# A change to a kernel

A Trainium2 kernel in raw Bass. Each change is traced through the code before it is run; then its result is given, and at the end why.

## The inputs

From the reference program:

~~~python
kernel_name = 'mk_gnn_preln_d1_gnn_r64_586c95'
~~~

The reference program's inputs, by name, type and shape:

~~~text
x: float32 [100000, 160]
src: int32 [25000]
dst: int32 [25000]
edge_attr_3: float32 [25000, 3]
edge_attr_64: float32 [25000, 64]
L0_gnn_W_skip0: float32 [64, 96]
L0_gnn_W_skip1: float32 [32, 32]
L0_gnn_W_nl0: float32 [64, 64]
L0_gnn_W_nl1: float32 [32, 32]
L0_gnn_W_fc1: float32 [64, 64]
L0_gnn_W_fc2: float32 [64, 224]
L0_gnn_W_out_s: float32 [96, 96]
L0_gnn_W_out_v: float32 [128, 32]
~~~

## The kernel

This version passes the check below. Parts that the changes do not touch are left out, as marked.

~~~python
from contextlib import ExitStack
import concourse.bass as bass
from concourse import mybir
ALU = mybir.AluOpType
ACT = mybir.ActivationFunctionType
F32 = mybir.dt.float32
F16 = mybir.dt.float16
BF16 = mybir.dt.bfloat16
I32 = mybir.dt.int32
AX_X = mybir.AxisListType.X
P = 128
EPS = 1e-5
def gnn_layer(nc, x, src, dst, edge_vec, edge_feat_t, w_skip0, w_skip1, w_nl0, w_nl1,
              w_fc1, w_fc2, w_out_s, w_out_v, out):
    N, F = x.shape
    S = w_skip0.shape[0]
    V = w_skip1.shape[0]
    SG = w_skip0.shape[1]
    W = w_fc2.shape[1]
    Z = SG + 3 * V
    assert (S, V, F, SG, W) == (64, 32, 160, 96, 224)
    ET, NT = src.shape
    GE = 4
    NG = NT // GE
    EF = w_fc1.shape[0]
    assert NT % GE == 0
    G = 8
    MN = P * G
    NM = -(-N // MN)
    LAST_P = (N - (NM - 1) * MN) // G
    assert N % G == 0
    BPM = G // 2
    NB = NM * BPM
    CAP = P // 2
    BR, BLOCK, BATCH = 20, 10, 5
    W_EVEN, W_ODD, SHARE, ROUND = 2.0 ** 4, 2.0 ** -12, 2.0 ** 16, 1.5 * 2.0 ** 23
    assert NT % BR == 0 and BR == 2 * BLOCK and BLOCK * ET < 2048 and ET * NT < 2 ** 15
    MW = 200
    LOCAL, NODE = Z, Z + 1
    TU = SG + 6 * V
    TS = 256
    messages = nc.dram_tensor("messages", (1 + ET * NT, MW), F32).ap()
    with ExitStack() as ctx:
        def sb(name, shape, dt=F32):
            return ctx.enter_context(nc.sbuf_tensor(name, shape, dt))
        def sem(name):
            return ctx.enter_context(nc.semaphore(name))
        ident = sb("ident", [P, P])
        tri_before = sb("tri_before", [ET, ET], F16)
        tri_rest = sb("tri_rest", [ET, ET], F16)
# ... lines 51 to 89 left out
        most_i = sb("most_i", [ET, 1], I32)
        wsk_a = sb("wsk_a", [P, SG + 2 * V])
        wsk_z = sb("wsk_z", [P, 4 * V])
        wnl_a = sb("wnl_a", [P, S + 2 * V])
        wnl_z = sb("wnl_z", [P, 4 * V])
        wfc1 = sb("wfc1", [2 * EF, 2 * EF])
        wfc2 = sb("wfc2", [2 * EF, W])
        wo_s = sb("wo_s", [S + V, SG])
        wo_v = sb("wo_v", [P, 2 * V])
        wo_u = sb("wo_u", [P, 2 * V])
# ... lines 100 to 102 left out
        both = sb("both", [ET, 2, BATCH])
# ... lines 104 to 108 left out
        D = 4
# ... lines 110 to 113 left out
        U, XU = 4, 8
        LV = 16
        SEED = 1597463007.0
        xb = sb("xb", [P, XU, G, F])
        n_stat = sb("n_stat", [P, 2, U * G, 6])
        n_sum = sb("n_sum", [P, 2, 5, U * G])
        n_seed = sb("n_seed", [P, 2, U * G], I32)
        n_step = sb("n_step", [P, 2, 2, U * G])
        n_rstd = sb("n_rstd", [P, 2, U * G])
        n_bias = sb("n_bias", [P, 2, U * G])
        nn = sb("nn", [P, 2, 2, F, 4])
        with ExitStack() as msg_ctx:
            def sb_msg(name, shape, dt=F32):
                return msg_ctx.enter_context(nc.sbuf_tensor(name, shape, dt))
            dst_g = sb_msg("dst_g", [P, D, GE], I32)
            xg = sb_msg("xg", [P, D, GE, F])
            ef = sb_msg("ef", [2 * EF, 2, 2 * ET])
            e_stat = sb_msg("e_stat", [ET, D, GE, 6])
            e_sum = sb_msg("e_sum", [ET, D, 5, GE])
            e_rstd = sb_msg("e_rstd", [ET, D, GE])
            e_bias = sb_msg("e_bias", [ET, D, GE])
            hn = sb_msg("hn", [ET, 2, F, GE])
            ht = sb_msg("ht", [P, 2, GE * ET])
            hz = sb_msg("hz", [P, 2, ET])
            hid = sb_msg("hid", [2 * EF, 2 * ET])
            w_sb = sb_msg("w_sb", [ET, 2, GE, W])
            tp = sb_msg("tp", [ET, 2, GE, 2 * TU])
            xvh = sb_msg("xvh", [ET, GE, 3, V])
            dot = sb_msg("dot", [ET, 2, GE, V])
            w4xv = sb_msg("w4xv", [ET, GE, 3, V])
            cr_a = sb_msg("cr_a", [ET, GE, 3, V])
            cr_b = sb_msg("cr_b", [ET, GE, 3, V])
            tpt = sb_msg("tpt", [P, 2, 3 * ET])
        RC = 10
        NC = NT // RC
        CREDIT = 2 * RC
        again = sb("again", [ET, 2, RC, MW])
        rel = sb("rel", [ET, 2, RC])
        macro_base = sb("macro_base", [ET, 1])
        iota_key = sb("iota_key", [ET, MN])
        key_hot = sb("key_hot", [ET, 2, MN])
        slot_m = sb("slot_m", [P, U, BPM], I32)
        mg = sb("mg", [P, U, BPM, MW])
        hot = sb("hot", [P, 2, BPM, P])
        nt_a = sb("nt_a", [P, 2, 4 * P])
        nt_z = sb("nt_z", [P, 2, P])
        sg = sb("sg", [P, 2, 4, V])
        ob = sb("ob", [P, U, G, F])
        s_in = sem("s_in")
        s_pad = sem("s_pad")
        s_w = sem("s_w")
        s_clr = sem("s_clr")
        s_const = sem("s_const")
        s_gp_steps = sem("s_gp_steps")
        s_dve_steps = sem("s_dve_steps")
        s_tab = sem("s_tab")
        s_sqrt = sem("s_sqrt")
        s_wready = sem("s_wready")
        s_row0 = sem("s_row0")
        s_held = sem("s_held")
        b_hot = sem("b_hot")
        b_pre = sem("b_pre")
        b_rank = sem("b_rank")
        b_off = sem("b_off")
        b_slot = sem("b_slot")
        b_split = sem("b_split")
        b_share = sem("b_share")
        b_dec = sem("b_dec")
        b_empty = sem("b_empty")
        b_const = sem("b_const")
        b_tab = sem("b_tab")
        b_rows_sb = sem("b_rows_sb")
        b_most = sem("b_most")
        b_fin = sem("b_fin")
        b_free = sem("b_free")
        b_last = sem("b_last")
        b_table = sem("b_table")
        e_idx = sem("e_idx")
        e_x = [sem(f"e_x{b}") for b in range(D)]
        e_f = [sem("e_f0"), sem("e_f1")]
        e_dot = sem("e_dot")
        e_cross = sem("e_cross")
        e_hu = sem("e_hu")
        e_fix = sem("e_fix")
        e_sums = sem("e_sums")
        e_var = sem("e_var")
        e_pw = sem("e_pw")
        e_ln = sem("e_ln")
        e_norm = sem("e_norm")
        e_t = sem("e_t")
        e_ht = sem("e_ht")
        e_h1 = sem("e_h1")
        e_hid = sem("e_hid")
        e_w = sem("e_w")
        e_wsb = sem("e_wsb")
        e_xs = sem("e_xs")
        e_px = sem("e_px")
        e_w4xv = sem("e_w4xv")
        e_gp = sem("e_gp")
        e_tp = sem("e_tp")
        e_tt = sem("e_tt")
        e_ttsb = sem("e_ttsb")
        e_m = sem("e_m")
        e_msb = sem("e_msb")
        e_st = [sem("e_st0"), sem("e_st1")]
        class Nodes:
            def __init__(self, name):
                self.x = [sem(f"{name}_x{u}") for u in range(XU)]
                self.idx = sem(f"{name}_idx")
                self.g = [sem(f"{name}_g{u}") for u in range(U)]
                self.root = sem(f"{name}_root")
                self.ln = sem(f"{name}_ln")
                self.norm = sem(f"{name}_norm")
                self.norm_d = sem(f"{name}_norm_d")
                self.t = sem(f"{name}_t")
                self.ht = sem(f"{name}_ht")
                self.hot = sem(f"{name}_hot")
                self.z = sem(f"{name}_z")
                self.sg = sem(f"{name}_sg")
                self.fs = sem(f"{name}_fs")
                self.mul = sem(f"{name}_mul")
                self.res = sem(f"{name}_res")
                self.st = [sem(f"{name}_st{u}") for u in range(U)]
        FIRST, SECOND, OPEN, ROUNDS = "first", "second", "open", "rounds"
        main = Nodes("n")
        redo = Nodes("r")
        r_iota = sem("r_iota")
        r_key = sem("r_key")
        r_m = [sem("r_m0"), sem("r_m1")]
        r_rel = sem("r_rel")
        r_base = sem("r_base")
        r_used = sem("r_used")
        weight_loads = [(wfc2[0:EF, :], w_fc2), (wfc2[EF:2 * EF, :], w_fc2)]
        for j in range(2):
            part = slice(EF * j, EF * j + EF)
            weight_loads.append((wfc1[part, part], w_fc1))
        weight_loads += [(wo_s[:, :], w_out_s), (wo_u[S:2 * S, V:2 * V], w_out_v[0:S, :]),
                         (wo_u[0:2 * V, 0:V], w_out_v[S:S + 2 * V, :]),
                         (wsk_a[0:S, 0:SG], w_skip0), (wnl_a[0:S, 0:S], w_nl0)]
        for j in range(2):
            weight_loads.append((wo_v[2 * V * j:2 * V * j + 2 * V, V * j:V * j + V], w_out_v[S:S + 2 * V, :]))
            rows = slice(S + V * j, S + V * j + V)
            weight_loads += [(wsk_a[rows, SG + V * j:SG + V * j + V], w_skip1),
                             (wnl_a[rows, S + V * j:S + V * j + V], w_nl1)]
        for j in range(4):
            cols = slice(V * j, V * j + V)
            weight_loads += [(wsk_z[j:P:4, cols], w_skip1), (wnl_z[j:P:4, cols], w_nl1)]
        def wait(eng, s, value):
            if not (isinstance(value, int) and value <= 0):
                eng.wait_ge(s, value)
        def earlier(q, b, depth, per):
            return q // depth * per if isinstance(q, int) else (q - b) * (per // depth)
        def edge_tiles(eng, body):
            def round_b(q):
                for k in range(BR):
                    body(q * BR + k, k, q)
            round_b(0)
            with eng.Fori(1, NT // BR - 1) as q:
                round_b(q)
            round_b(NT // BR - 1)
        def tile_exists(t):
            return not isinstance(t, int) or 0 <= t < NT
        def groups(eng, body):
            loops = (NG - 3 - D) // D
            for q in range(D):
                body(q, q % D)
            with eng.Fori(0, loops) as r:
                for b in range(D):
                    body(D * r + (D + b), b)
            for q in range(D * (loops + 1), NG + 3):
                body(q, q % D)
        def within(q):
            return not isinstance(q, int) or 0 <= q < NG
        def chunks(eng, body):
            with eng.Fori(0, NC // 2) as r:
                body(2 * r, 0)
                body(2 * r + 1, 1)
        def macros(eng, body):
            full = (NM - 4 - XU) // XU
            for i in range(XU):
                body(i, i % XU)
            with eng.Fori(0, full) as r:
                for u in range(XU):
                    body(XU * r + (XU + u), u)
            for i in range(XU + XU * full, NM):
                body(i, i % XU)
        def macro_exists(i):
            return not isinstance(i, int) or 0 <= i < NM
        with ExitStack() as psum_ctx:
            def ps(name, shape, dt=F32):
                return psum_ctx.enter_context(nc.psum_tensor(name, shape, dt))
            bank = [ps(f"bank{i}", [P, 1024]) for i in range(4)]
            p_cnt = [bank[0][0:ET, 512 * j:512 * j + NB] for j in range(2)]
            p_tab = [bank[1][:, 0:NB], bank[2][:, 0:NB]]
            p_t = bank[0][:, 0:GE * ET]
            p_h = p_t[:, 0:2 * ET]
            p_tz = bank[0][:, 512:512 + ET]
            p_w = bank[1][0:ET, :].rearrange("p (t c) -> p t c", c=TS)[:, :, 0:W]
            p_x = bank[2][0:ET, :].rearrange("p (t c) -> p t c", c=TS)[:, :, 0:F]
            p_xs = p_x[:, :, 0:S]
            p_xv = p_x[:, :, S:F].rearrange("p t (i k) -> p t i k", i=3)
            p_m = bank[3][0:ET, 0:2 * (V + Z)].rearrange("p (t c) -> p t c", c=V + Z)
            p_tt = bank[3][:, 512:512 + 3 * ET]
            q_t = [bank[0][:, 0:512], bank[0][:, 512:1024]]
            q_tz = [bank[1][:, 0:P], bank[1][:, 512:512 + P]]
            q_z = [bank[2 + h][:, :].rearrange("p (t c) -> p t c", c=TS) for h in range(2)]
            block = psum_ctx.enter_context(nc.Block())
            @block.sync
            def _(sp):
                sp.dma_start(src_i[:], src).then_inc(s_in, 16)
                sp.dma_start(vec[:], edge_vec).then_inc(s_in, 16)
                sp.wait_ge(s_pad, 1)
                sp.dma_start(dst_i[0:ET, :], dst).then_inc(s_in, 16)
                sp.wait_ge(s_clr, 1)
                for to, of in weight_loads:
                    sp.dma_start(to, of).then_inc(s_w, 16)
                sp.dma_start(messages[0:1, :], row0[:, :]).then_inc(s_row0, 16)
                def store_msgs(p, b):
                    sp.wait_ge(e_fix, p + 1)
                    rows = messages[bass.ds(p * (GE * ET) + 1, GE * ET), :]
                    sp.dma_start(rows.rearrange("(t p) c -> p t c", p=ET), msg[:, b, :, 0:MW]).then_inc(e_st[b], 16)
                def load_f(q, c):
                    wait(sp, e_h1, q - 1)
                    sp.dma_start(ef[:, c, :], edge_feat_t[bass.ds(q * (2 * EF), 2 * EF), :]).then_inc(e_f[c], 16)
                load_f(0, 0)
                def round_e(q, b):
                    if within(q + 1):
                        load_f(q + 1, 1 - b % 2)
                    if within(q - 3):
                        store_msgs(q - 3, 1 - b % 2)
                def nodes(n, every, parts=(FIRST, SECOND, OPEN, ROUNDS)):
                    def load_x(i, u):
                        rows = x[bass.ds(i * MN, MN), :].rearrange("(p g) f -> p g f", g=G)
                        sp.dma_start(xb[:, u, :, :], rows).then_inc(n.x[u], 16)
                    def load_last(u):
                        rows = x[(NM - 1) * MN:N, :].rearrange("(p g) f -> p g f", g=G)
                        sp.dma_start(xb[0:LAST_P, u, :, :], rows).then_inc(n.x[u], 16)
                    def store_o(i, u):
                        sp.wait_ge(n.res, i + 1)
                        if isinstance(i, int) and i == NM - 1:
                            rows = out[(NM - 1) * MN:N, :].rearrange("(p g) f -> p g f", g=G)
                            sp.dma_start(rows, ob[0:LAST_P, u % U, :, :]).then_inc(n.st[u % U], 16)
                        else:
                            rows = out[bass.ds(i * MN, MN), :].rearrange("(p g) f -> p g f", g=G)
                            sp.dma_start(rows, ob[:, u % U, :, :]).then_inc(n.st[u % U], 16)
                    if OPEN in parts:
                        for i in range(XU):
                            load_x(i, i)
                    if ROUNDS not in parts:
                        return
                    def round_n(i, u):
                        if macro_exists(i - 1):
# ... lines 366 to 368 left out
                        elif macro_exists(i + 7) and macro_exists(i - 1):
                            load_x(i + 7, (u + 7) % XU)
                        if every:
                            def chunk(k, b):
                                sp.wait_ge(r_used, RC * (i * NC + k - 1) + CREDIT)
                                rows = messages[bass.ds(k * (RC * ET) + 1, RC * ET), :]
                                sp.dma_start(again[:, b, :, :], rows.rearrange("(t p) c -> p t c", p=ET)
                                             ).then_inc(r_m[b], 16)
# ... lines 377 to 379 left out
                    for u in range(U):
                        sp.wait_ge(n.st[u], 16 * len(range(u, NM, U)))
                nodes(main, False, (OPEN,))
                groups(sp, round_e)
                nodes(main, False, (ROUNDS,))
                sp.wait_ge(b_fin, 1)
                with sp.If(sp.value_load(most_i[0:1, 0:1]) > CAP):
                    nodes(redo, True)
            @block.gpsimd
            def _(pool):
                pool.memset(dst_i[:], 0).then_inc(s_pad, 1)
                pool.memset(neg_half[:], -0.5).then_inc(s_const, 1)
                pool.memset(ident[:], 0.0).then_inc(s_gp_steps, 1)
                pool.memset(tri_before[:], 0.0).then_inc(s_gp_steps, 1)
                pool.memset(tri_rest[:], 0.0).then_inc(s_gp_steps, 1)
# ... lines 395 to 397 left out
                pool.wait_ge(s_gp_steps, 3)
                pool.affine_select(out=ident[:], in_=ident[:], compare_op=ALU.not_equal, fill=1.0, base=0,
                                   pattern=[[-1, P]], channel_multiplier=1).then_inc(s_const, 1)
                pool.affine_select(out=tri_before[:], in_=tri_before[:], compare_op=ALU.is_ge, fill=1.0, base=0,
# ... lines 402 to 404 left out
                def gathers(q, b):
                    wait(pool, e_norm, q - D + 1)
                    pool.wait_ge(e_idx, q + 1)
                    pool.sem_inc(s_held, 1)
                    for t in range(GE):
                        pool.indirect_dma_start(xg[:, b, t, :], None, x[:, :],
                                                bass.IndirectOffsetOnAxis(ap=dst_g[:, b, t:t + 1], axis=0)
                                                ).then_inc(e_x[b], 16)
                def scales(q, b):
                    pool.wait_ge(e_var, q + 1)
                    pool.tensor_tensor(e_rstd[:, b, :], e_sum[:, b, 4, :], neg_half[0:ET, 0:GE], ALU.pow).then_inc(e_pw, 1)
# ... lines 416 to 450 left out
                def round_e(q, b):
# ... lines 452 to 455 left out
                    if within(q - 1):
# ... lines 457 to 462 left out
                        pool.tensor_tensor(cr_a[:, :, 2, :], w4xv[:, :, 0, :],
                                           h[:, :, 1:2].to_broadcast((ET, GE, V)), ALU.mult).then_inc(e_gp, 1)
                def nodes(n, every):
                    def fetch(i, u):
                        m = u % U
                        wait(pool, n.z, 2 * (i - U) + 2)
                        pool.wait_ge(n.idx, i + 1)
                        pool.sem_inc(s_held, 1)
                        for k in range(BPM):
                            pool.indirect_dma_start(mg[:, m, k, :], None, messages[:, :],
                                                    bass.IndirectOffsetOnAxis(ap=slot_m[:, m, k:k + 1], axis=0)
                                                    ).then_inc(n.g[m], 16)
                    if not every:
                        fetch(0, 0)
                        fetch(1, 1)
                    def round_n(i, u):
                        if macro_exists(i + 2) and not every:
                            fetch(i + 2, (u + 2) % XU)
                    macros(pool, round_n)
# ... lines 482 to 485 left out
                pool.wait_ge(e_st[1], 16 * (NG // 2))
                nodes(main, False)
                pool.wait_ge(b_fin, 1)
                with pool.If(pool.value_load(most_i[0:1, 0:1]) > CAP):
                    pool.iota(iota_i[:], pattern=[[1, 4], [G, P]], base=0, channel_multiplier=0).then_inc(r_iota, 1)
                    nodes(redo, True)
            @block.vector
            def _(dve):
                steps = [0]
                def link(ins):
                    steps[0] += 1
                    ins.then_inc(s_dve_steps, 1)
                    dve.wait_ge(s_dve_steps, steps[0])
                for t in (wfc1, wo_v, wo_u, wsk_a, wsk_z, wnl_a, wnl_z, row0, zeros_w):
                    last = dve.memset(t[:], 0.0)
                link(last)
# ... lines 502 to 506 left out
                def rows_of(q, b):
                    wait(dve, e_x[b], earlier(q, b, D, 64))
                    dve.tensor_copy(dst_g[:, b, :], dst_i[:, bass.ds(q * GE, GE)]).then_inc(e_idx, 1)
# ... lines 510 to 537 left out
                def shift(bias, sums, rstd):
                    return dve.scalar_tensor_tensor(out=bias, in0=sums[:, 2, :], scalar=-0.5, in1=rstd,
                                                    op0=ALU.mult, op1=ALU.mult)
                def shift_e(q, b):
                    dve.wait_ge(e_pw, q + 1)
                    shift(e_bias[:, b, :], e_sum[:, b, :, :], e_rstd[:, b, :]).then_inc(e_ln, 1)
                def stats_e(q, b):
                    dve.wait_ge(e_x[b], earlier(q, b, D, 64) + 64)
                    wait(dve, e_norm, q - D + 1)
                    layer_norm(xg[0:ET, b, :, :], e_stat[:, b, :, :], e_sum[:, b, :, :], e_sums, 3 * q, e_var)
                dve.memset(empty[:, 0, :], 0.0)
                link(dve.memset(empty[:, 1, :], 0.5))
                def bins_of(t, k):
                    wait(dve, b_tab, t - BR + 1)
                    dve.tensor_scalar(bin_hot[:, k, :], iota_bin[0:ET, :], bin_of[:, bass.ds(t, 1)],
                                      weight[:, bass.ds(t, 1)], ALU.is_equal, ALU.mult).then_inc(b_hot, 1)
# ... lines 554 to 608 left out
                for j in range(2):
                    same, cross = slice(2 * V * j, 2 * V * j + V), slice(2 * V * j + V, 2 * V * j + 2 * V)
                    dve.tensor_scalar(wo_v[same, :], wo_v[same, :], 1.0 / 64.0, None, ALU.mult)
                    last = dve.tensor_scalar(wo_v[cross, :], wo_v[cross, :], 1.5 ** 0.5 / 64.0, None, ALU.mult)
                dve.tensor_scalar(wsk_a[:, SG:F], wsk_a[:, SG:F], 0.5, None, ALU.mult)
                last = dve.tensor_scalar(wsk_z[:], wsk_z[:], 0.5, None, ALU.mult)
                last.then_inc(s_wready, 1)
                dve.wait_ge(b_tab, NT)
# ... lines 617 to 645 left out
                def products(p, c):
# ... lines 647 to 656 left out
                    dve.tensor_tensor(xvh[:], h3.to_broadcast((ET, GE, 3, V)), p_xv, ALU.mult).then_inc(e_dot, 1)
                    parts = tp[:, c, :, SG:SG + 6 * V].rearrange("p t (i k) -> p t i k", i=3)
                    dve.tensor_tensor(tp[:, c, :, :].rearrange("p t (j k) -> p t j k", j=2)[:, :, :, 0:S],
                                      w[:, :, 0:2 * S].rearrange("p t (j k) -> p t j k", j=2),
# ... lines 661 to 679 left out
                def complete(p, c):
                    h3 = hat[:, bass.ds(p * GE, GE), 0:3].unsqueeze(3).to_broadcast((ET, GE, 3, V))
                    v = msg[:, c, :, SG:Z].rearrange("p t (i k) -> p t i k", i=3)
                    dve.wait_ge(e_msb, 2 * p + 2)
                    wait(dve, e_fix, p)
                    dve.tensor_tensor(hu[:], msg[:, c, :, Z:Z + V].unsqueeze(2).to_broadcast((ET, GE, 3, V)), h3,
                                      ALU.mult).then_inc(e_hu, 1)
                    dve.wait_ge(e_hu, p + 1)
                    dve.tensor_tensor(v, v, hu[:], ALU.add)
                    dve.tensor_copy(msg[:, c, :, LOCAL:NODE + 1], place_of[:, bass.ds(p * GE, GE), :]).then_inc(e_fix, 1)
                def round_e(q, b):
# ... lines 691 to 702 left out
                    if isinstance(q, int) and q == NG:
                        nodes(main, False, (FIRST,))
                    if isinstance(q, int) and q == NG + 2:
                        nodes(main, False, (SECOND, OPEN))
                def nodes(n, every, parts=(FIRST, SECOND, OPEN, ROUNDS)):
                    def stats_n(i, u, first=0, last=G):
                        if first == 0:
                            dve.wait_ge(n.x[u], earlier(i, u, XU, 16) + 16)
                        for g in range(first, last):
                            done = dve.bn_stats(n_stat[:, u // U, u % U * G + g, :], xb[:, u, g, :])
                        if last == G and (u % U == U - 1 or isinstance(i, int) and i == NM - 1):
                            done.then_inc(n.root, 1)
                    def level(i, u):
                        return (i - u) * (LV // U) + u // U * LV
                    def spread(i, u):
                        b, base = u // U, level(i, u)
                        stat, sums = n_stat[:, b, :, :], n_sum[:, b, :, :]
                        dve.wait_ge(n.root, base + 1)
                        dve.tensor_tensor(sums[:, 0, :], stat[:, :, 1], stat[:, :, 4], ALU.subtract)
                        dve.tensor_tensor(sums[:, 1, :], stat[:, :, 2], stat[:, :, 5], ALU.add)
                        dve.tensor_tensor(sums[:, 2, :], stat[:, :, 1], stat[:, :, 4], ALU.add).then_inc(n.root, 1)
                    def squares(i, u):
                        b, base = u // U, level(i, u)
                        sums = n_sum[:, b, :, :]
                        dve.wait_ge(n.root, base + 2)
                        dve.tensor_tensor(sums[:, 3, :], sums[:, 0, :], sums[:, 0, :], ALU.mult)
                        dve.tensor_scalar(sums[:, 1, :], sums[:, 1, :], 1.0 / F, EPS, ALU.mult, ALU.add).then_inc(n.root, 1)
                    def variance(i, u):
                        b, base = u // U, level(i, u)
                        sums = n_sum[:, b, :, :]
                        dve.wait_ge(n.root, base + 3)
                        dve.scalar_tensor_tensor(out=sums[:, 4, :], in0=sums[:, 3, :], scalar=0.25, in1=sums[:, 1, :],
                                                 op0=ALU.mult, op1=ALU.add).then_inc(n.root, 1)
                    def halve(i, u):
                        b, base = u // U, level(i, u)
                        dve.wait_ge(n.root, base + 4)
                        dve.tensor_scalar(n_seed[:, b, :], n_sum[:, b, 4, :].bitcast(I32), 1, None,
                                          ALU.logical_shift_right).then_inc(n.root, 1)
                    def seed(i, u):
                        b, base = u // U, level(i, u)
                        wait(dve, n.norm, 2 * (i - U))
                        dve.wait_ge(n.root, base + 5)
                        dve.tensor_scalar(n_rstd[:, b, :].bitcast(I32), n_seed[:, b, :], -1.0, SEED, ALU.mult,
                                          ALU.add).then_inc(n.root, 2)
                    def root_a(i, u, k):
                        b, base = u // U, level(i, u) + 3 * k
                        y = n_rstd[:, b, :]
                        dve.wait_ge(n.root, base + 7)
                        dve.tensor_tensor(n_step[:, b, 0, :], y, y, ALU.mult).then_inc(n.root, 1)
                    def root_b(i, u, k):
                        b, base = u // U, level(i, u) + 3 * k
                        dve.wait_ge(n.root, base + 8)
                        dve.scalar_tensor_tensor(out=n_step[:, b, 1, :], in0=n_step[:, b, 0, :], scalar=-0.5,
                                                 in1=n_sum[:, b, 4, :], op0=ALU.mult, op1=ALU.mult).then_inc(n.root, 1)
                    def root_c(i, u, k):
                        b, base = u // U, level(i, u) + 3 * k
                        y = n_rstd[:, b, :]
                        dve.wait_ge(n.root, base + 9)
                        dve.scalar_tensor_tensor(out=y, in0=n_step[:, b, 1, :], scalar=1.5, in1=y,
                                                 op0=ALU.add, op1=ALU.mult).then_inc(n.root, 1)
                    def shift_n(i, u):
                        b, base = u // U, level(i, u)
                        dve.wait_ge(n.root, base + 16)
                        shift(n_bias[:, b, :], n_sum[:, b, :, :], n_rstd[:, b, :]).then_inc(n.ln, U)
                    def hot_n(i, u, half):
                        m = u % U
                        if half == 0:
                            dve.wait_ge(n.g[m], earlier(i, m, U, 64) + 64)
                            wait(dve, n.z, 2 * (i - 2) + 2)
                        bins = slice(2 * half, 2 * half + 2)
                        made = dve.tensor_tensor(hot[:, u % 2, bins, :], iota_local[:].unsqueeze(1).to_broadcast((P, 2, P)),
                                                 mg[:, m, bins, LOCAL:LOCAL + 1].to_broadcast((P, 2, P)), ALU.is_equal)
                        if half == 1:
                            made.then_inc(n.hot, 1)
                    def gate(i, u, h):
                        if h == 0:
                            wait(dve, n.st[u % U], earlier(i, u % U, U, 16))
                        dve.wait_ge(n.sg, 2 * i + h + 1)
                        z = q_z[h]
                        o = ob[:, u % U, 4 * h:4 * h + 4, :]
                        dve.wait_ge(n.fs, 2 * i + h + 1)
                        for j in range(3):
                            part = slice(SG + V * j, SG + V * j + V)
                            last = dve.scalar_tensor_tensor(out=o[:, :, S + V * j:S + V * j + V], in0=sg[:, h, :, :], scalar=1.0,
                                                            in1=z[:, :, part], op0=ALU.add, op1=ALU.mult)
                        last.then_inc(n.mul, 1)
                    def residual(i, u):
                        dve.wait_ge(n.mul, 2 * i + 2)
                        o = ob[:, u % U, :, :]
                        dve.tensor_tensor(o, o, xb[:, u, :, :], ALU.add).then_inc(n.res, 1)
                    def places(i):
                        def chunk(k, b):
                            c = i * NC + k
                            dve.wait_ge(r_m[b], (c + (2 if b == 0 else 1)) // 2 * 16 if isinstance(c, int)
                                        else (c + (2 if b == 0 else 1)) * 8)
                            dve.tensor_scalar(rel[:, b, :], again[:, b, :, NODE], macro_base[:, :], None,
                                              ALU.subtract).then_inc(r_rel, 1)
                            dve.wait_ge(r_rel, c + 1)
                            for t in range(RC):
                                m = c * RC + t
                                dve.wait_ge(r_used, m - 1 + CREDIT)
                                dve.tensor_scalar(key_hot[:, t % 2, :], iota_key[:], rel[:, b, t:t + 1], None,
                                                  ALU.is_equal).then_inc(n.hot, 1)
# ... lines 806 to 808 left out
                    def norm_last(i, u):
                        wait(dve, n.t, 2 * (i - 2) + 1)
                        dve.wait_ge(n.ln, i - u % U + U)
                        c = u % U * G + 3
                        dve.tensor_scalar(nn[:, u % 2, 0, :, 3], xb[:, u, 3, :], n_rstd[:, u // U, c:c + 1],
                                          n_bias[:, u // U, c:c + 1], ALU.mult, ALU.add).then_inc(n.norm_d, 1)
                    if FIRST in parts:
# ... lines 816 to 842 left out
                    if ROUNDS not in parts:
                        return
                    if not every:
                        hot_n(0, 0, 0)
                        hot_n(0, 0, 1)
                    def round_n(i, u):
# ... lines 849 to 863 left out
                        if extract:
                            variance(j, w)
                        if macro_exists(i + 1) and not every:
                            hot_n(i + 1, after, 0)
                            if extract:
# ... lines 869 to 899 left out
                        elif measure:
                            stats_n(s, v)
                        if every:
                            places(i)
                        gate(i, u, 0)
# ... lines 905 to 909 left out
                groups(dve, round_e)
                nodes(main, False, (ROUNDS,))
                dve.wait_ge(b_fin, 1)
                with dve.If(dve.value_load(most_i[0:1, 0:1]) > CAP):
# ... lines 914 to 917 left out
                    dve.wait_ge(r_key, 1)
                    nodes(redo, True)
            @block.scalar
            def _(act):
                act.wait_ge(s_tab, 1)
                act.activation(vec_r[:], vec_d2[:], ACT.Sqrt).then_inc(s_sqrt, 1)
                def norm_e(q, b, tiles):
                    act.wait_ge(e_ln, q + 1)
                    wait(act, e_t, q - 1)
                    for t in tiles:
                        last = act.activation(hn[:, b % 2, :, t], xg[0:ET, b, t, :], ACT.Relu,
                                              bias=e_bias[:, b, t:t + 1], scale=e_rstd[:, b, t:t + 1])
                    if GE - 1 in tiles:
                        last.then_inc(e_norm, 1)
                act.wait_ge(b_const, 1)
                def tile_b(t, k, q):
                    if k % BATCH < BATCH - 1:
# ... lines 935 to 940 left out
                        r = k % BLOCK
                        act.activation(slot_v[:, r, :], off_slot[:, s, :], ACT.Relu, bias=row_no[:, r:r + 1],
                                       scale=neg_row[:, r:r + 1]).then_inc(b_slot, 1)
                    if isinstance(t, int) and t == BR - 1:
# ... lines 945 to 950 left out
                def round_e(q, b):
                    c = b % 2
                    def take(t):
                        p = q - 2
                        if within(p):
                            act.wait_ge(e_tt, GE * p + t + 1)
                            wait(act, e_m, GE * p + t - 1)
                            act.activation(tpt[:, t % 2, :], p_tt, ACT.Copy).then_inc(e_ttsb, 1)
                    def put(p, c, j):
                        if within(p):
                            act.wait_ge(e_m, GE * p + 2 * j + 2)
                            if j == 0:
                                wait(act, e_st[c], earlier(p, c, 2, 16))
                            act.activation(msg[:, c, 2 * j:2 * j + 2, :], p_m, ACT.Copy).then_inc(e_msb, 1)
                    if within(q):
                        act.wait_ge(e_t, q + 1)
                        wait(act, e_xs, q - 1)
                        act.activation(ht[:, c, :], p_t, ACT.Copy)
                        act.activation(hz[:, c, :], p_tz, ACT.Copy).then_inc(e_ht, 1)
                    put(q - 3, 1 - c, 1)
                    take(0)
                    if within(q):
                        act.wait_ge(e_h1, q + 1)
                        wait(act, e_w, q)
                        act.activation(hid[:], p_h, ACT.Relu).then_inc(e_hid, 1)
                    take(1)
                    if within(q + 1):
                        norm_e(q + 1, (b + 1) % D, range(0, 2))
                    take(2)
                    put(q - 2, c, 0)
                    if within(q + 1):
                        norm_e(q + 1, (b + 1) % D, range(2, 4))
                    take(3)
                    if within(q):
                        act.wait_ge(e_w, q + 1)
                        wait(act, e_tp, q - 1)
                        act.activation(w_sb[:, c, :, :], p_w, ACT.Copy).then_inc(e_wsb, 1)
                    if isinstance(q, int) and q == NG + 2:
                        nodes(main, False, (OPEN,))
                def nodes(n, every, parts=(FIRST, SECOND, OPEN, ROUNDS)):
                    def norm(i, u, h):
                        act.wait_ge(n.ln, i - u % U + U)
                        wait(act, n.t, 2 * (i - 2) + h + 1)
                        for g in range(4 * h, 4 * h + 3 + h):
                            c = u % U * G + g
                            last = act.activation(nn[:, u % 2, h, :, g % 4], xb[:, u, g, :], ACT.Relu,
                                                  bias=n_bias[:, u // U, c:c + 1], scale=n_rstd[:, u // U, c:c + 1])
                        last.then_inc(n.norm, 1)
                    def evacuate(i, h):
                        act.wait_ge(n.t, 2 * i + h + 1)
                        wait(act, n.z, 2 * i + h - 1)
                        act.activation(nt_a[:, h, :], q_t[h], ACT.Relu)
                        act.activation(nt_z[:, h, :], q_tz[h], ACT.Relu).then_inc(n.ht, 1)
                    def gates(i, u, h):
                        if h == 0:
                            wait(act, n.st[u % U], earlier(i, u % U, U, 16))
                        act.wait_ge(n.z, 2 * i + h + 1)
                        wait(act, n.mul, 2 * i + h - 1)
                        act.activation(sg[:, h, :, :], q_z[h][:, :, S:SG], ACT.Tanh, scale=0.5).then_inc(n.sg, 1)
                        act.activation(ob[:, u % U, 4 * h:4 * h + 4, 0:S], q_z[h][:, :, 0:S], ACT.Silu).then_inc(n.fs, 1)
                    def rows_of(i, u):
                        m = u % U
                        wait(act, n.g[m], earlier(i, m, U, 64))
                        act.activation(slot_m[:, m, :], slots_i[:, bass.ds(i * BPM, BPM)], ACT.Copy).then_inc(n.idx, 1)
                    if OPEN in parts:
                        norm(0, 0, 0)
                        norm(0, 0, 1)
                        if not every:
                            act.wait_ge(b_fin, 1)
                            for i in range(U):
                                rows_of(i, i)
                    if ROUNDS not in parts:
                        return
                    evacuate(0, 0)
                    def round_n(i, u):
                        if macro_exists(i - 1):
                            gates(i - 1, (u + 7) % XU, 1)
                        evacuate(i, 1)
                        if macro_exists(i + 1):
                            norm(i + 1, (u + 1) % XU, 0)
                        gates(i, u, 0)
                        if macro_exists(i + 1):
                            evacuate(i + 1, 0)
                            norm(i + 1, (u + 1) % XU, 1)
                        if macro_exists(i + 4) and not every:
                            rows_of(i + 4, (u + 4) % XU)
                    macros(act, round_n)
                    gates(NM - 1, (NM - 1) % XU, 1)
                groups(act, round_e)
                nodes(main, False, (ROUNDS,))
                act.wait_ge(b_fin, 1)
                with act.If(act.value_load(most_i[0:1, 0:1]) > CAP):
                    nodes(redo, True)
            @block.tensor
            def _(pe):
                pe.wait_ge(b_hot, 1)
                for o in (*p_cnt, *p_tab):
                    pe.matmul(o, zeros_h[0:ET, 0:o.shape[0]], zeros_h[0:ET, :], start=True, stop=False,
                              skip_group_check=True)
                def count(k, tri, of, stop=False):
                    return pe.matmul(p_cnt[k % 2], tri[:], bin_hot[:, of % BR, :], start=False, stop=stop,
                                     skip_group_check=True)
                def table(t, k, q):
                    if k % BLOCK == 0:
                        wait(pe, b_empty, 2 * q + k // BLOCK - 1)
                    if k % BATCH == BATCH - 1:
                        pe.wait_ge(b_last, BR // BATCH * q + k // BATCH + 1)
                    else:
                        pe.wait_ge(b_slot, (BR - BR // BATCH) * q + k - k // BATCH + 1)
                    closing = isinstance(t, int) and t >= NT - 2 * BLOCK and k % BLOCK == BLOCK - 1
                    pe.matmul(p_tab[k // BLOCK % 2], slot_v[:, k % BLOCK, :], bin_hot[:, k, :], start=False, stop=closing,
                              skip_group_check=True).then_inc(b_tab, 1)
                count(0, tri_before, 0).then_inc(b_pre, 1)
                pe.wait_ge(b_hot, 2)
                count(1, ones_h, 0)
                count(1, tri_before, 1).then_inc(b_pre, 1)
                def tile_b(t, k, q):
                    if tile_exists(t + 2):
                        pe.wait_ge(b_hot, t + 3)
                    pe.wait_ge(b_rank, t + 1)
                    count(k, tri_rest, k, not tile_exists(t + 2))
                    if tile_exists(t + 2):
                        count(k, ones_h, k + 1)
                        count(k, tri_before, k + 2).then_inc(b_pre, 1)
                    if tile_exists(t - BLOCK):
                        table(t - BLOCK, (k - BLOCK) % BR, q if k >= BLOCK else q - 1)
# ... lines 1077 to 1080 left out
                pe.wait_ge(s_w, 16 * len(weight_loads))
                idt = ident[0:ET, 0:ET]
                TURN = (0, SG, SG + P)
                def turn_rows(q, c):
                    pe.wait_ge(e_norm, q + 1)
                    wait(pe, e_ht, q)
                    wait(pe, e_hid, q)
                    for t in range(GE):
                        pe.transpose(p_t[:, t * ET:(t + 1) * ET], hn[:, c, 0:P, t], idt)
                    pe.transpose(p_tz, hn[:, c, P:F, :], idt).then_inc(e_t, 1)
                turn_rows(0, 0)
                def round_e(q, b):
                    p, c = q - 2, b % 2
                    def turn(t, p=p, c=c):
                        if not within(p):
                            return
                        if t == 0:
                            pe.wait_ge(e_tp, p + 1)
                        wait(pe, e_ttsb, GE * p + t)
                        for i in range(3):
                            last = pe.transpose(p_tt[:, i * ET:(i + 1) * ET], tp[:, c, t, TURN[i]:TURN[i] + P], idt)
                        last.then_inc(e_tt, 1)
                    def project(t):
                        if not within(p):
                            return
                        pe.wait_ge(e_ttsb, GE * p + t + 1)
                        if isinstance(p, int) and p + t == 0:
# ... lines 1108 to 1110 left out
                        a = tpt[:, t % 2, :]
                        pe.matmul(p_m[:, t % 2, 0:SG], a[0:SG, 0:ET], wo_s[:], start=(t % 2 == 0), stop=True,
                                  skip_group_check=True)
                        pe.matmul(p_m[:, t % 2, SG:SG + 2 * V], a[:, ET:2 * ET], wo_v[:], start=False, stop=True,
                                  skip_group_check=True)
                        last = pe.matmul(p_m[:, t % 2, SG + 2 * V:Z + V], a[:, 2 * ET:3 * ET], wo_u[:],
                                         start=False, stop=True, skip_group_check=True)
                        last.then_inc(e_m, 1)
                    def weights(tiles):
                        if not within(q):
                            return
                        if 0 in tiles:
                            pe.wait_ge(e_hid, q + 1)
                            wait(pe, e_wsb, q)
                        for t in tiles:
                            part = slice(EF * (t // 2), EF * (t // 2) + EF)
                            last = pe.matmul(p_w[:, t, :], hid[part, t % 2 * ET:(t % 2 + 1) * ET], wfc2[part, :],
                                             start=True, stop=True)
                        if GE - 1 in tiles:
                            last.then_inc(e_w, 1)
                    if within(q):
                        pe.wait_ge(e_f[c], earlier(q, c, 2, 16) + 16)
                        pe.wait_ge(e_ht, q + 1)
                        pe.matmul(p_h, wfc1[:], ef[:, c, :], start=True, stop=True).then_inc(e_h1, 1)
                    turn(1)
                    project(0)
                    weights((0, 2))
                    turn(2)
                    project(1)
                    weights((1, 3))
                    turn(3)
                    project(2)
                    if within(q + 1):
                        turn_rows(q + 1, 1 - c)
                    project(3)
                    turn(0, p + 1, 1 - c)
                    if within(q):
                        wait(pe, e_px, q)
                        for t in range(GE):
                            pe.matmul(p_x[:, t, 0:P], ht[:, c, t * ET:(t + 1) * ET], wnl_a[:],
                                      start=(t % 2 == 0), stop=True, skip_group_check=True)
                            if t % 2 == 1:
                                j = t // 2
                                last = pe.matmul(p_x[:, 2 * j:2 * j + 2, P:F], hz[:, c, :],
                                                 wnl_z[:, 2 * V * j:2 * V * j + 2 * V],
                                                 start=False, stop=True, skip_group_check=True)
                        last.then_inc(e_xs, 1)
                groups(pe, round_e)
                pe.wait_ge(e_msb, 2 * NG)
                def nodes(n, every):
                    def turn(i, u, h):
                        pe.wait_ge(n.norm, 2 * i + h + 1)
                        if h == 0:
                            pe.wait_ge(n.norm_d, i + 1)
                        wait(pe, n.ht, 2 * i + h - 1)
                        for t in range(4):
                            pe.transpose(q_t[h][:, t * P:(t + 1) * P], nn[:, u % 2, h, 0:P, t], ident[:])
                        pe.transpose(q_tz[h], nn[:, u % 2, h, P:F, :], ident[:]).then_inc(n.t, 1)
                    def skip(i, h):
                        z = q_z[h]
                        pe.wait_ge(n.ht, 2 * i + h + 1)
                        wait(pe, n.mul, 2 * i + h - 1)
                        for t in range(4):
                            pe.matmul(z[:, t, 0:F], nt_a[:, h, t * P:(t + 1) * P], wsk_a[:], start=(t % 2 == 0),
                                      stop=False, skip_group_check=True)
                            if t % 2 == 1:
                                j = t // 2
                                pe.matmul(z[:, 2 * j:2 * j + 2, F:Z], nt_z[:, h, :],
                                          wsk_z[:, 2 * V * j:2 * V * j + 2 * V],
                                          start=False, stop=every, skip_group_check=True)
                    def add(i, u, h):
                        pe.wait_ge(n.hot, i + 1)
                        for t in (0, 2, 1, 3):
                            slots = slice(CAP * (t // 2), CAP * (t // 2) + CAP)
                            pair = 2 * h + t % 2
                            last = pe.matmul(q_z[h][:, t, 0:Z], hot[slots, u % 2, pair, :], mg[slots, u % U, pair, 0:Z],
                                             start=False, stop=True, skip_group_check=True)
                        last.then_inc(n.z, 1)
                    def add_every(i):
                        def chunk(k, b):
                            for t in range(RC):
                                pe.wait_ge(n.hot, (i * NC + k) * RC + t + 1)
                                for g in range(G):
                                    last = pe.matmul(q_z[g // 4][:, g % 4, 0:Z], key_hot[:, t % 2, g * P:g * P + P],
                                                     again[:, b, t, 0:Z], start=False, stop=True, skip_group_check=True)
                                last.then_inc(r_used, 1)
                        chunks(pe, chunk)
                        for h in range(2):
                            pe.matmul(q_z[h][:, 0, 0:Z], zeros_w[:], again[:, 0, 0, 0:Z], start=False, stop=True,
                                      skip_group_check=True).then_inc(n.z, 1)
                    turn(0, 0, 0)
                    def round_n(i, u):
                        turn(i, u, 1)
                        skip(i, 0)
                        if not every:
                            add(i, u, 0)
                        if macro_exists(i + 1):
                            turn(i + 1, (u + 1) % XU, 0)
                        skip(i, 1)
                        if every:
                            add_every(i)
                        else:
                            add(i, u, 1)
                    macros(pe, round_n)
                nodes(main, False)
                pe.wait_ge(b_fin, 1)
                with pe.If(pe.value_load(most_i[0:1, 0:1]) > CAP):
                    pe.sem_inc(r_used, CREDIT)
                    nodes(redo, True)
_WEIGHTS = ["W_skip0", "W_skip1", "W_nl0", "W_nl1", "W_fc1", "W_fc2", "W_out_s", "W_out_v"]
def _swap(a, rows, cols):
    import numpy as _np
    n = a.shape[0]
    v = a[:, 64:].reshape(n, rows, cols).transpose(0, 2, 1).reshape(n, rows * cols)
    return _np.ascontiguousarray(_np.concatenate([a[:, :64], v], axis=1))
def layout(inputs):
    import numpy as _np
# ... lines 1228 to 1237 left out
    for name in _WEIGHTS:
        arrays[name] = _np.ascontiguousarray(_np.asarray(inputs[f"L0_gnn_{name}"]))
    return arrays
def kernel(**inputs):
    import concourse.bacc as _bacc
    from concourse import mybir as _mybir
    from concourse.bass_utils import run_bass_kernel_spmd as _run
    arrays = layout(inputs)
    nc = _bacc.Bacc("TRN2", target_bir_lowering=False, num_devices=1)
    args = [nc.dram_tensor(n, a.shape, _mybir.dt.from_np(a.dtype), kind="ExternalInput").ap()
            for n, a in arrays.items()]
    out = nc.dram_tensor("out_0_dram", arrays["x"].shape, _mybir.dt.float32, kind="ExternalOutput").ap()
    gnn_layer(nc, *args, out)
    r = _run(nc, [arrays], core_ids=[0])
    return _swap(r.results[0]["out_0_dram"], 3, 32)
~~~

## The check

Each version is built for the chip and then run in the instruction-level simulator with its race detector on. The run must end, and the outputs must be finite and agree with the reference within bounds. A version can fail by a data race, a semaphore race, a deadlock, NaN or inf, wrong values, a read of memory that it has not written, or a refusal by the build. The simulator fills memory that was never written with NaN and refuses most reads of bytes that still belong to an earlier tile.

## Change 1, to the kernel above

~~~diff
--- before.py
+++ after.py
@@ -155,8 +155,7 @@
         slot_m = sb("slot_m", [P, U, BPM], I32)
         mg = sb("mg", [P, U, BPM, MW])
         hot = sb("hot", [P, 2, BPM, P])
-        nt_a = sb("nt_a", [P, 2, 4 * P])
-        nt_z = sb("nt_z", [P, 2, P])
+        nt = sb("nt", [P, 2, 5 * P])
         sg = sb("sg", [P, 2, 4, V])
         ob = sb("ob", [P, U, G, F])
         s_in = sem("s_in")
@@ -228,6 +227,7 @@
                 self.t = sem(f"{name}_t")
                 self.ht = sem(f"{name}_ht")
                 self.hot = sem(f"{name}_hot")
+                self.cross = sem(f"{name}_cross")
                 self.z = sem(f"{name}_z")
                 self.sg = sem(f"{name}_sg")
                 self.fs = sem(f"{name}_fs")
@@ -314,8 +314,7 @@
             p_xv = p_x[:, :, S:F].rearrange("p t (i k) -> p t i k", i=3)
             p_m = bank[3][0:ET, 0:2 * (V + Z)].rearrange("p (t c) -> p t c", c=V + Z)
             p_tt = bank[3][:, 512:512 + 3 * ET]
-            q_t = [bank[0][:, 0:512], bank[0][:, 512:1024]]
-            q_tz = [bank[1][:, 0:P], bank[1][:, 512:512 + P]]
+            q_t = [bank[h][:, 0:5 * P] for h in range(2)]
             q_z = [bank[2 + h][:, :].rearrange("p (t c) -> p t c", c=TS) for h in range(2)]
             block = psum_ctx.enter_context(nc.Block())
             @block.sync
@@ -999,8 +998,7 @@
                     def evacuate(i, h):
                         act.wait_ge(n.t, 2 * i + h + 1)
                         wait(act, n.z, 2 * i + h - 1)
-                        act.activation(nt_a[:, h, :], q_t[h], ACT.Relu)
-                        act.activation(nt_z[:, h, :], q_tz[h], ACT.Relu).then_inc(n.ht, 1)
+                        act.activation(nt[:, h, :], q_t[h], ACT.Relu).then_inc(n.ht, 1)
                     def gates(i, u, h):
                         if h == 0:
                             wait(act, n.st[u % U], earlier(i, u % U, U, 16))
@@ -1165,19 +1163,30 @@
                         wait(pe, n.ht, 2 * i + h - 1)
                         for t in range(4):
                             pe.transpose(q_t[h][:, t * P:(t + 1) * P], nn[:, u % 2, h, 0:P, t], ident[:])
-                        pe.transpose(q_tz[h], nn[:, u % 2, h, P:F, :], ident[:]).then_inc(n.t, 1)
+                        pe.transpose(q_t[h][:, 4 * P:5 * P], nn[:, u % 2, h, P:F, :], ident[:]).then_inc(n.t, 1)
                     def skip(i, h):
                         z = q_z[h]
                         pe.wait_ge(n.ht, 2 * i + h + 1)
                         wait(pe, n.mul, 2 * i + h - 1)
-                        for t in range(4):
-                            pe.matmul(z[:, t, 0:F], nt_a[:, h, t * P:(t + 1) * P], wsk_a[:], start=(t % 2 == 0),
-                                      stop=False, skip_group_check=True)
-                            if t % 2 == 1:
-                                j = t // 2
-                                pe.matmul(z[:, 2 * j:2 * j + 2, F:Z], nt_z[:, h, :],
-                                          wsk_z[:, 2 * V * j:2 * V * j + 2 * V],
-                                          start=False, stop=every, skip_group_check=True)
+                        def scalars(t, start):
+                            return pe.matmul(z[:, t, 0:SG], nt[0:S, h, t * P:(t + 1) * P], wsk_a[0:S, 0:SG],
+                                      start=start, stop=False, skip_group_check=True)
+                        def vectors(t, start):
+                            pe.matmul(z[:, t, SG:F], nt[S:P, h, t * P:(t + 1) * P], wsk_a[S:P, SG:F],
+                                      start=start, stop=False, skip_group_check=True)
+                        vectors(0, True)
+                        scalars(2, True)
+                        vectors(1, False)
+                        scalars(3, False).then_inc(n.cross, 1)
+                        for j in range(2):
+                            pe.matmul(z[:, 2 * j:2 * j + 2, F:Z], nt[:, h, 4 * P:5 * P],
+                                      wsk_z[:, 2 * V * j:2 * V * j + 2 * V], start=False, stop=every,
+                                      skip_group_check=True)
+                        pe.wait_ge(n.cross, 2 * i + h + 1)
+                        scalars(0, False)
+                        vectors(2, False)
+                        scalars(1, False)
+                        vectors(3, False)
                     def add(i, u, h):
                         pe.wait_ge(n.hot, i + 1)
                         for t in (0, 2, 1, 3):
~~~

### Trace

1. The hunks, in order.
- SBUF: `nt_a` [P,2,512] and `nt_z` [P,2,128] merge into `nt` [P,2,640].
- New semaphore `cross` in `Nodes`, once for `main`, once for `redo`.
- PSUM: `q_t[h]` becomes `bank[h][:, 0:640]`; `q_tz` goes.
- `evacuate`: one Relu from `q_t[h]` into `nt[:, h, :]`, incrementing `n.ht`.
- `turn`: the fifth transpose writes `q_t[h][:, 512:640]`.
- `skip`: each 128-row `wsk_a` matmul splits into `scalars` (partitions 0:64) and `vectors` (64:128), reordered, with an increment and a wait on `n.cross`.

2. Space. `nt` takes 2·640·4 = 5120 bytes per partition, equal to 4096 + 1024 before. Semaphores grow by two. Each `Nodes` goes from 8+1+4+12+4 = 29 to 30. The printed others number 12 `s_`, 17 `b_`, 27 `e_` and 7 `r_`, that is 63. The total is 123, against the 256 that the Trainium skill gives in "Trainium Kernel Development and Optimization".

3. PSUM map. Each `bank[i]` is [P,1024] fp32, two 2 KiB banks; call the halves of `bank[i]` hardware banks 2i and 2i+1. `q_t[0]` fills bank 0 and columns 0:128 of bank 1. `q_t[1]` fills bank 2 and part of bank 3. Each transpose writes 128 columns: 0:128 up to 384:512 in the first bank, 512:640 in the second. None straddles column 512. The two halves h now share no bank.

4. Does `evacuate` collide with `turn`? ScalarE waits `act.wait_ge(n.t, 2 * i + h + 1)`, and `n.t` rides on the fifth transpose, the last one issued. `turn(i, u, h)` waits `wait(pe, n.ht, 2 * i + h - 1)`. At i=1, h=0 that is `n.ht` ≥ 1, raised by `evacuate(0, 0)`, the last reader of `bank[0]`. At i=3, h=1 it is 6, raised by `evacuate(2, 1)`. `n.ht` still rises once per `evacuate`, now on its only instruction, so the counts hold. The removed activation carried no wait. All 640 columns read are written by the five transposes.

5. A 640-column ScalarE read crosses from one bank to the next. The left standing `act.activation(w_sb[:, c, :, :], p_w, ACT.Copy)` spans columns 0 to 992, and more to the point the free size of 640 is under the 4K PSUM limit of the engine, with both banks owned by this h alone during the read. The operand is legal.

6. Overwrite of `nt`. `evacuate(i, h)` waits `wait(act, n.z, 2 * i + h - 1)`. For i=1, h=0, `n.z` ≥ 1 comes from the last matmul of `add(0, 0, 0)`, issued after all ten matmuls of `skip(0, 0)`. The Trainium skill, in "TensorE: Matmul & The Clock Gate", states that matmuls start and end in program order, so those reads of `nt[:, 0, :]` are over. On the `every` path `n.z` rises at the end of `add_every(i)`, after both skips.

7. Values. `wsk_a` is zeroed by the memset loop, then loaded at `[0:S, 0:SG]` and at rows 64:96 × columns 96:128, rows 96:128 × columns 128:160. It is block-diagonal. So `scalars` gives columns 0:96 from rows 0:64, and `vectors` gives columns 96:160 from rows 64:128; the dropped products are with zeros. Shapes: `scalars` has lhsT [64,128], rhs [64,96]; `vectors` has lhsT [64,128], rhs [64,64]. In `vectors` both operands start at partition 64, a legal row position. The output starts at partition 0 with 128 partitions. The 0.5 scale on `wsk_a[:, SG:F]` still covers the block read. `nt[:, h, 512:640]` replaces `nt_z[:, h, :]` one for one.

8. Written-bits. With TS = 256, `z[:, 0]` and `z[:, 1]` lie in bank A (columns 0:512), `z[:, 2]` and `z[:, 3]` in bank B. Issue order:
- `vectors(0, True)`: A, columns 96:160, clears A's bits on all four quadrants.
- `scalars(2, True)`: B, columns 0:96, clears B's bits.
- `vectors(1, False)`: A, 352:416. `scalars(3, False)`: B, 256:352.
- j=0: A, 160:192 and 416:448. j=1: B, the same columns.
- `scalars(0)`: A, 0:96. `vectors(2)`: B, 96:160. `scalars(1)`: A, 256:352. `vectors(3)`: B, 352:416.
Each bank gets one `start=True`, on its first write. Every later write lands on disjoint columns with clear bits and overwrites. Columns 0:192 of every t are written once, so `add` accumulates onto set bits everywhere.

9. Row tiles on one bank. The Trainium skill, in "PSUM — Partial Sum Buffer", warns that writes from different row tiles into one bank collide unless software orders them. Before the wait, bank A gets only rows 64:128 and bank B only rows 0:64. After it, A gets rows 0:64 and B rows 64:128. Is the swap guarded? `pe.wait_ge(n.cross, 2 * i + h + 1)` is met by completion of `scalars(3, False)`, and by completion order also of `vectors(1, False)` before it. The two full-height j matmuls between use all 128 rows, so they conflict on the array with either half and are not a second tile of the 64-row mode.

10. The hand-over to `add`. The unchanged order (0, 2, 1, 3) has `slots` 0:64 for t=0,1 into bank A and 64:128 for t=2,3 into bank B. That matches the second half of `skip`: A on rows 0:64, B on rows 64:128. In `round_n`, `add(i, u, 0)` follows `skip(i, 0)` directly, and `add(i, u, 1)` follows `skip(i, 1)`. No bank changes row tile without a wait.

11. The entry to the next `skip` on the same h. `vectors(0, True)` puts rows 64:128 on bank A, last written by `add` from rows 0:64. `wait(pe, n.mul, 2 * i + h - 1)` needs `gate(i-1, h)`, which waits on `n.sg` and `n.fs`, which wait on `n.z` from that `add`. The old writes and the readers of `z` are finished.

12. `n.cross` counts. Skips run (0,0), (0,1), (1,0) and so on, one increment each: waits 1, 2, 3. At i=5, h=1 the wait is 12 after twelve increments; at i = NM-1, h=1 it is 2·NM. The next increment is issued only after this wait on the same queue, so one increment alone can meet it. The incrementing matmul precedes the wait and needs nothing later, so no cycle forms. Inside `Fori` the value has the same form as the `n.ht` wait. `redo` counts on its own semaphore from 0.

13. Phase boundary. `bank[1]` was `p_w`, read by ScalarE in `round_e` for q ≤ NG-1. `pe.wait_ge(e_msb, 2 * NG)` is met by the last `put`, a later instruction on the strict-FIFO ScalarE queue. `bank[0]` reads by ScalarE precede it likewise. Parts of VectorE's `round_e`, `products` and `round_n` are left out; the printed lines show no use of the removed names or of these banks there.

14. Weighing. No fault was found in values, bits, counts or space. The riskiest new access is `scalars(0, False)` writing bank A from rows 0:64 after `vectors(1, False)` wrote it from rows 64:128; `pe.wait_ge(n.cross, 2 * i + h + 1)` closes it. A residual doubt is that the increment sits on a matmul into bank B, so bank A's order rests on program-order completion. The forecast is a pass.

Verdict before the run: it passes the check (chance of passing: 80 in 100).

### Result

The version passed the check.

## Why change 1 passed

A near version failed with a data race:

~~~text
PsumBankConflict: PSUM bank conflict (core 0): PE WRITE(bank2) and the earlier PE WRITE(bank2) both use PSUM bank 4, partitions 0-31, and nothing orders them: the earlier instruction is PE instruction #2816 and engine PE is only synchronized with PE instructions through #2808. PSUM collision: two Tensor Engine matmuls from different row tiles (stationary operands at SBUF partitions 64 and 0, tiling mode 64x128) write the same PSUM bank quadrant (partitions 0-127 and 0-127) without ordering. The PE array runs different row tiles of one tiling mode concurrently; on trn2 this is NRT error 1004 (PSUM_COLLISION) at 4 or more fp32 columns per matmul and silently wrong sums at 1-2 columns.
[cut]
~~~

From that version to this one:

~~~diff
--- before.py
+++ after.py
@@ -228,4 +228,5 @@
                 self.ht = sem(f"{name}_ht")
                 self.hot = sem(f"{name}_hot")
+                self.cross = sem(f"{name}_cross")
                 self.z = sem(f"{name}_z")
                 self.sg = sem(f"{name}_sg")
@@ -1169,5 +1170,5 @@
                         wait(pe, n.mul, 2 * i + h - 1)
                         def scalars(t, start):
-                            pe.matmul(z[:, t, 0:SG], nt[0:S, h, t * P:(t + 1) * P], wsk_a[0:S, 0:SG],
+                            return pe.matmul(z[:, t, 0:SG], nt[0:S, h, t * P:(t + 1) * P], wsk_a[0:S, 0:SG],
                                       start=start, stop=False, skip_group_check=True)
                         def vectors(t, start):
@@ -1177,9 +1178,10 @@
                         scalars(2, True)
                         vectors(1, False)
-                        scalars(3, False)
+                        scalars(3, False).then_inc(n.cross, 1)
                         for j in range(2):
                             pe.matmul(z[:, 2 * j:2 * j + 2, F:Z], nt[:, h, 4 * P:5 * P],
                                       wsk_z[:, 2 * V * j:2 * V * j + 2 * V], start=False, stop=every,
                                       skip_group_check=True)
+                        pe.wait_ge(n.cross, 2 * i + h + 1)
                         scalars(0, False)
                         vectors(2, False)
~~~

The change splits each `wsk_a` matmul of `skip` into `scalars` (operands at partition 0) and `vectors` (operands at partition 64), and both kinds write each bank of `q_z[h]`. The rule comes from the Trainium skill, "PSUM — Partial Sum Buffer": different row tiles must not write one bank at once, and software must order them. The message states the same rule. The old `skip` used 128-row matmuls, so it had no such pair.

Bank 4 is columns 0:512 of `bank[2]`, holding `z[:, 0]` and `z[:, 1]` for h = 0. The message names stationary operands at partitions 64 and 0, likely `vectors(0, True)` or `vectors(1, False)` against `scalars(0, False)`. In the near version only other matmuls, `scalars(3, False)` and the two j matmuls among them, stood between them on the queue, and that did not count as ordering.

The passing version adds `scalars(3, False).then_inc(n.cross, 1)` and `pe.wait_ge(n.cross, 2 * i + h + 1)` before `scalars(0, False)`. The increment rides on the last of the first four matmuls, so the wait covers both banks: the message counts synchronization "through" an instruction number, and the Trainium skill, "TensorE: Matmul & The Clock Gate", says matmuls end in program order. After the wait the tiles match those of `add`: rows 0:64 on the first bank, 64:128 on the second. A run on the chip: not run.

The trace in hindsight. The forecast was right. Step 9 decided it: it found the swap of row tiles on each bank and the `n.cross` wait that guards it, the same line whose absence failed the near version. Step 2 miscounts: the printed `e_` semaphores number 33 (four in `e_x`, two each in `e_f` and `e_st`), so the printed others are 69 and the total is 129, still under 256. The doubt of step 14, an increment on a matmul into the other bank, is settled for the simulator only; the chip is not run. Step 9's remark on the j matmuls was a guess; the near run shows that the race detector does not count them as ordering the two tiles. Step 13 rested partly on left-out VectorE lines, and step 11 on the partly left-out calls of `gate`; the memset loop, the loads and the 0.5 scale that step 7 names are printed.

To carry over. When a 128-row matmul is split into 64-row tiles, list for each PSUM bank which row tile writes it in issue order. At every point where the tile changes between matmuls of one tiling mode that write the same bank quadrant, check for a semaphore wait that proves the earlier tile's matmul complete, or an explicit drain; for the race detector, queue order and full-height matmuls in between do not serve.
